# A change to a kernel

A Trainium2 kernel in raw Bass for eight cores. Each change is traced through the code before it is run; then its result is given, and at the end why.

## The inputs

From the reference program:

~~~python
kernel_name = 'mk_seq_postln_d1_jaxref_4096_555321'
def setup_inputs(seed: int = 0):
    np.random.seed(seed)
    _w = jnp.asarray
    def _L0_attn_setup():
        import jax, jax.numpy as jnp
        import numpy as np
        BLOCK_H = 32
        BLOCK_W = 32
        N_FEAT = 4096
        K_FEAT = 4096
        key = jax.random.key(seed)
        k1, k2, k3 = jax.random.split(key, 3)
        data = jax.random.normal(k1, (4, 1024, K_FEAT), dtype=jnp.float32)
        weight = jax.random.normal(k2, (N_FEAT, K_FEAT), dtype=jnp.float32) * 0.02
        nb, kb = (N_FEAT // BLOCK_H, K_FEAT // BLOCK_W)
        block_pattern = jax.random.randint(k3, (nb, kb), 0, 2, dtype=jnp.int32)
        mask = jnp.repeat(jnp.repeat(block_pattern, BLOCK_H, axis=0), BLOCK_W, axis=1)
        return {'data': data, 'weight': weight, 'mask': mask}
    _L0_attn_in = _L0_attn_setup()
    def _L0_ffn_setup():
        import jax, jax.numpy as jnp
        import numpy as np
        OUT, IN = (4096, 4096)
        PACKED = (OUT * IN + 1) // 2
        def _dequant_weight(weight_packed, scale, zero_point):
            low = (weight_packed & 15).astype(jnp.float32)
            high = (weight_packed >> 4 & 15).astype(jnp.float32)
            unpacked = jnp.stack([low, high], axis=1).reshape(-1)
            w = unpacked[:OUT * IN].reshape(OUT, IN)
            return (w - zero_point) * scale
        key = jax.random.key(seed)
        k1, k2, k3, k4, k5 = jax.random.split(key, 5)
        x = jax.random.normal(k1, (4, 2048, IN), dtype=jnp.float32)
        weight_packed = jax.random.randint(k2, (PACKED,), 0, 256, dtype=jnp.int32)
        scale = jax.random.uniform(k3, (OUT, 1), dtype=jnp.float32) * 0.01 + 0.0001
        zero_point = jax.random.uniform(k4, (OUT, 1), dtype=jnp.float32) * 8.0
        bias = jax.random.normal(k5, (OUT,), dtype=jnp.float32) * 0.02
        return {'x': x, 'weight_packed': weight_packed, 'scale': scale, 'zero_point': zero_point, 'bias': bias}
    _L0_ffn_in = _L0_ffn_setup()
    _d = {
        "L0_attn_data": _L0_attn_in["data"],
        "L0_attn_weight": _L0_attn_in["weight"],
        "L0_attn_mask": _L0_attn_in["mask"],
        "L0_ffn_weight_packed": _L0_ffn_in["weight_packed"],
        "L0_ffn_scale": _L0_ffn_in["scale"],
        "L0_ffn_zero_point": _L0_ffn_in["zero_point"],
        "L0_ffn_bias": _L0_ffn_in["bias"],
    }
    _x0 = _d["L0_attn_data"]
    _d["L0_attn_data"] = jax.random.normal(jax.random.fold_in(jax.random.key(seed), 1), (2, 4096, 4096), dtype=_x0.dtype)
    del _x0
    return _d
~~~

## The kernel

This version passes the check below.

~~~python
import numpy as np
from contextlib import ExitStack
import concourse.bass as bass
import concourse.mybir as mybir
from concourse.bass_utils import run_bass_kernel_spmd
F32 = mybir.dt.float32
BF16 = mybir.dt.bfloat16
I32 = mybir.dt.int32
AF = mybir.ActivationFunctionType
ALU = mybir.AluOpType
AX = mybir.AxisListType
N_CORES = 8
KAPPA = 0.5 ** 0.5
def build_program(D, SC):
    assert D == 4096 and SC == 1024
    C = 32
    HW = 512
    NV0 = 1
    NCG = 8
    NCH = 8
    nc = bass.Bass("TRN2", target_bir_lowering=False,
                   dynamic_dma_scratch_size=1024)
    t_xk = nc.dram_tensor("xk", [NCG, 128, 4 * SC], F32, kind="ExternalInput")
    t_w0 = nc.dram_tensor("w0", [NCG, 128, 512 * NV0], F32, kind="ExternalInput")
    t_w1 = nc.dram_tensor("w1", [C - NV0, 2, 128, 2048], F32, kind="ExternalInput")
    t_mk = nc.dram_tensor("mk", [C, 2, 128, 2048], I32, kind="ExternalInput")
    t_pk = nc.dram_tensor("pk", [NCH, 8, 64, 2048], I32, kind="ExternalInput")
    t_szb = nc.dram_tensor("szb", [NCH, 3 * HW], F32, kind="ExternalInput")
    t_sh = nc.dram_tensor("sh", [128, 1], I32, kind="ExternalInput")
    t_out = nc.dram_tensor("out", [SC, D], F32, kind="ExternalOutput")
    with ExitStack() as st_:
        E = st_.enter_context
        xbuf = E(nc.sbuf_tensor("xbuf", [128, 2 * C * HW], BF16))
        hbuf = E(nc.sbuf_tensor("hbuf", [128, 2 * C * HW], BF16))
        ring = E(nc.sbuf_tensor("ring", [128, 20480], F32))
        acc = E(nc.sbuf_tensor("acc", [128, 3072], F32))
        ones = E(nc.sbuf_tensor("ones", [128, 128], F32))
        invd = E(nc.sbuf_tensor("invd", [128, 1], F32))
        one1 = E(nc.sbuf_tensor("one1", [128, 1], F32))
        epsk = E(nc.sbuf_tensor("epsk", [128, 1], F32))
        bmr = E(nc.sbuf_tensor("bmr", [128, 2 * 2 * C], F32))
        bm = E(nc.sbuf_tensor("bm", [128, 4 * C], F32))
        shs = E(nc.sbuf_tensor("shs", [128, 1], I32))
        epsc = E(nc.sbuf_tensor("epsc", [128, 1], F32))
        mv1 = E(nc.sbuf_tensor("mv1", [128, 16], F32))
        nv1 = E(nc.sbuf_tensor("nv1", [128, 8], F32))
        rr1 = E(nc.sbuf_tensor("rr1", [128, 8], F32))
        esum = E(nc.sbuf_tensor("esum", [128, 8], F32))
        st2 = E(nc.sbuf_tensor("st2", [128, 128], F32))
        red2 = E(nc.sbuf_tensor("red2", [128, 16], F32))
        mv2 = E(nc.sbuf_tensor("mv2", [128, 16], F32))
        nv2 = E(nc.sbuf_tensor("nv2", [128, 8], F32))
        rr2 = E(nc.sbuf_tensor("rr2", [128, 8], F32))
        nm2 = E(nc.sbuf_tensor("nm2", [128, 8], F32))
        ring_bf = ring.bitcast(BF16)
        ring_i = ring.bitcast(I32)
        hst = hbuf.bitcast(F32)
        x_i = xbuf.bitcast(I32)
        x_f = xbuf.bitcast(F32)
        h_i = hbuf.bitcast(I32)
        ps = [E(nc.psum_tensor("ps%d" % i, [128, HW], F32)) for i in range(8)]
        RB_WM, RB_WR, RB_MR = 0, 32768, 57344
        def f32_at(byte, n):
            return ring[:, byte // 4: byte // 4 + n]
        def i32_at(byte, n):
            return ring_i[:, byte // 4: byte // 4 + n]
        def bf_at(byte, n):
            return ring_bf[:, byte // 2: byte // 2 + n]
        def wm_w(v, c):
            o = 4096 * (v % 4) + 128 * c
            return ring_bf[:, o: o + 128]
        def xt(h, c):
            o = C * HW * h + HW * c
            return xbuf[:, o: o + HW]
        def ht(h, v):
            o = C * HW * h + HW * v
            return hbuf[:, o: o + HW]
        def slab(v):
            return bf_at(RB_WR + 1024 * v, HW) if v < 24 else bf_at(1024 * (v - 24), HW)
        def slab4(k):
            return bf_at(RB_WR + 4096 * k, 4 * HW) if k < 6 else bf_at(4096 * (k - 6), 4 * HW)
        def hct(j, n):
            o = D * j + HW * n
            return xbuf[:, o: o + HW]
        def tmp(t):
            return f32_at(8192 + 2048 * t, HW)
        def fout(j, half):
            b = 16384 if j % 2 == 0 else RB_MR
            return f32_at(b + 8192 * half, 2048)
        def bcrow(n, r):
            o = 1536 * (n % 2) + HW * r
            return acc[:, o: o + HW]
        def acc_s(h):
            return acc[:, HW * h: HW * (h + 1)]
        def acc_q(h):
            return acc[:, SC + HW * h: SC + HW * (h + 1)]
        def acc_e(h):
            o = (4 * D * h + 3072) // 2
            return x_f[:, o: o + HW]
        def sqb(i):
            return acc[:, 2 * SC + HW * (i % 2): 2 * SC + HW * (i % 2 + 1)]
        def junk(t):
            return bf_at(8192 + 2048 * t, HW)
        mbs = tmp(3)
        def idx(v, h):
            if v < C - 4:
                return 2 * v + h
            return 2 * (C - 4) + 4 * h + (v - (C - 4))
        vh = sorted(((v, h) for v in range(C) for h in range(2)), key=lambda a: idx(*a))
        def bank1(v, h):
            return (2 * v + h) % 8
        BANK2 = (2, 4, 6, 1, 5, 7, 0, 3)
        def sem(name):
            return E(nc.semaphore(name))
        q_sh = sem("q_shift")
        q_x = [sem("q_x%d" % i) for i in range(4)]
        q_m = [sem("q_mask%d" % i) for i in range(3)]
        q_w = [sem("q_w%d" % i) for i in range(3)]
        q_pk = [sem("q_packed%d" % i) for i in range(3)]
        q_bc = [sem("q_rows%d" % i) for i in range(2)]
        q_tr = [sem("q_transposed%d" % i) for i in range(NCH)]
        q_out = [sem("q_out%d" % i) for i in range(4)]
        s_cst = sem("s_constants")
        s_az = sem("s_acc_zeroed")
        s_red = sem("s_mask_reduced")
        s_bm = sem("s_block_mask")
        s_xc = sem("s_x_cast")
        s_rt = sem("s_x_regrouped")
        s_wf = sem("s_w_masked")
        s_g1 = sem("s_gemm1")
        s_ev = sem("s_h_evicted")
        s_sq = sem("s_h_squared")
        s_as = sem("s_acc_sum")
        s_aq = sem("s_acc_squares")
        s_mb = sem("s_mean_bcast")
        s_mc = sem("s_mean_copied")
        s_st = sem("s_stats_columns")
        s_sc = sem("s_stats_scaled")
        s_nv = sem("s_negvar1")
        s_ln = sem("s_logvar1")
        s_r = sem("s_rstd1")
        s_cen = sem("s_h_centered")
        s_ea = sem("s_acc_centered")
        s_em = sem("s_centered_cols")
        s_es = sem("s_centered_sum")
        s_zs = sem("s_zero_scaled")
        s_un = sem("s_unpacked")
        s_cast = sem("s_slab_cast")
        s_slab = sem("s_slab_free")
        s_g2 = sem("s_gemm2")
        s_a, s_b, s_c, s_x2 = sem("s_epi_scale"), sem("s_epi_zero"), sem("s_epi_res"), sem("s_epi_x2")
        s_q2 = sem("s_squares2")
        s_red2, s_mv2, s_nv2 = sem("s_sums2"), sem("s_means2"), sem("s_negvar2")
        s_ln2, s_r2, s_nm2 = sem("s_logvar2"), sem("s_rstd2"), sem("s_shift2")
        s_fa, s_fv = sem("s_final_scalar"), sem("s_final_vector")
        blk = E(nc.Block())
        @blk.sync
        def _(e):
            def load_mask(i):
                if i >= 3:
                    e.wait_ge(s_red, i - 2)
                e.dma_start(out=i32_at(RB_MR + 8192 * (i % 3), 2048),
                            in_=t_mk.ap()[i // 2, i % 2]).then_inc(q_m[i % 3], 16)
            def load_x(g):
                if g >= 4:
                    e.wait_ge(s_xc, g - 3)
                e.dma_start(out=hst[:, 4096 * (g % 4): 4096 * (g % 4 + 1)],
                            in_=t_xk.ap()[g]).then_inc(q_x[g % 4], 16)
            def load_w0(g):
                if g >= 3:
                    e.wait_ge(s_wf, g - 2)
                e.dma_start(out=f32_at(RB_WR + 8192 * (g % 3), 512 * NV0),
                            in_=t_w0.ap()[g]).then_inc(q_w[g % 3], 16)
            def load_w(v, j):
                i = NCG + 2 * (v - NV0) + j
                e.wait_ge(s_wf, i - 2)
                e.dma_start(out=f32_at(RB_WR + 8192 * (i % 3), 2048),
                            in_=t_w1.ap()[v - NV0, j]).then_inc(q_w[i % 3], 16)
            def load_rows(n):
                if n < 2:
                    e.wait_ge(s_st, 2)
                    e.wait_ge(s_mb, 2)
                    e.wait_ge(s_aq, 2 * C)
                else:
                    e.wait_ge(s_x2, 8 * (n - 1))
                e.dma_start(out=acc[:, 1536 * (n % 2): 1536 * (n % 2 + 1)],
                            in_=bass.AP(t_szb, 1536 * n, [[0, 128], [1, 1536]])
                            ).then_inc(q_bc[n % 2], 16)
            def transpose_h(n):
                for h in range(2):
                    e.wait_ge(s_g1, 60 + 4 * h)
                    if n >= 6:
                        e.wait_ge(s_em, h + 1)
                    for v in range(4 * n, 4 * n + 4):
                        e.wait_ge(s_cen, C * h + v + 1)
                        dst = bass.AP(xbuf, 4 * D * h + 128 * v,
                                      [[2 * C * HW, 128], [D, 4], [1, 128]])
                        e.dma_start_transpose(out=dst, in_=ht(h, v)).then_inc(q_tr[n], 16)
            e.dma_start(out=shs[:], in_=t_sh.ap()).then_inc(q_sh, 16)
            for i in range(2 * NV0):
                load_mask(i)
            for g in range(NCG):
                load_x(g)
                load_w0(g)
            for v in range(NV0, C):
                load_mask(2 * v)
                load_mask(2 * v + 1)
                load_w(v, 0)
                load_w(v, 1)
            transpose_h(0)
            load_rows(0)
            load_rows(1)
            transpose_h(1)
            for n in range(2, NCH):
                load_rows(n)
                transpose_h(n)
            for j in range(8):
                for half in range(2):
                    if j < 7:
                        e.wait_ge(s_fa, 2 * j + half + 1)
                    elif half == 0:
                        e.wait_ge(s_fv, 1)
                    else:
                        e.wait_ge(s_fa, 15)
                    e.dma_start(out=t_out.ap()[128 * j: 128 * (j + 1),
                                               2048 * half: 2048 * (half + 1)],
                                in_=fout(j, half)).then_inc(q_out[2 * (j % 2) + half], 16)
            for i in range(4):
                e.wait_ge(q_out[i], 64)
        @blk.gpsimd
        def _(e):
            e.memset(acc[:, 0: 2 * SC], 0.0).then_inc(s_az, 1)
            e.wait_ge(s_az, 1)
            def add_stats(i):
                v, h = vh[i]
                e.wait_ge(s_ev, i + 1)
                if v > 0:
                    e.wait_ge(s_as, idx(v - 1, h) + 1)
                e.tensor_tensor(acc_s(h), acc_s(h), ht(h, v), ALU.add).then_inc(s_as, 1)
                e.wait_ge(s_sq, i + 1)
                if v > 0:
                    e.wait_ge(s_aq, idx(v - 1, h) + 1)
                e.tensor_tensor(acc_q(h), acc_q(h), sqb(i), ALU.add).then_inc(s_aq, 1)
            def add_centered(h, v):
                e.wait_ge(s_cen, C * h + v + 1)
                if v == 1:
                    e.wait_ge(s_g1, 60 + 4 * h)
                    e.tensor_tensor(acc_e(h), ht(h, 0), ht(h, 1), ALU.add).then_inc(s_ea, 1)
                else:
                    e.wait_ge(s_ea, (C - 1) * h + v - 1)
                    e.tensor_tensor(acc_e(h), acc_e(h), ht(h, v), ALU.add).then_inc(s_ea, 1)
            def scale_zero(n):
                e.wait_ge(q_bc[n % 2], 16 * (n // 2 + 1))
                e.tensor_tensor(bcrow(n, 1), bcrow(n, 1), bcrow(n, 0), ALU.mult).then_inc(s_zs, 1)
            for i in range(2 * C - 4):
                add_stats(i)
            for t in range(4):
                add_stats(2 * C - 4 + t)
                for v in range(5 * t + 1, 5 * t + 6):
                    add_centered(0, v)
            for v in range(21, C):
                add_centered(0, v)
            scale_zero(0)
            for v in range(1, C):
                add_centered(1, v)
            for n in range(1, NCH):
                scale_zero(n)
        @blk.vector
        def _(e):
            def reduce_mask(i):
                e.wait_ge(q_m[i % 3], 16 * (i // 3 + 1))
                src = i32_at(RB_MR + 8192 * (i % 3), 2048).rearrange("p (b n) -> p b n", b=2)
                e.tensor_reduce(bmr[:, 2 * i: 2 * i + 2], src, AX.X, ALU.add).then_inc(s_red, 1)
                e.wait_ge(s_red, i + 1)
                e.tensor_scalar(bm[:, 2 * i: 2 * i + 2], bmr[:, 2 * i: 2 * i + 2],
                                0.0, None, ALU.is_gt).then_inc(s_bm, 1)
            def cast_x(g):
                e.wait_ge(q_x[g % 4], 16 * (g // 4 + 1))
                dst = bass.AP(xbuf, 4 * g * HW,
                              [[2 * C * HW, 128], [HW, 4], [C * HW, 2], [1, HW]])
                src = hst[:, 4096 * (g % 4): 4096 * (g % 4 + 1)].rearrange(
                    "p (c h s) -> p c h s", h=2, s=HW)
                e.tensor_copy(dst, src).then_inc(s_xc, 1)
            def regroup_x(h, q):
                e.wait_ge(s_xc, NCG)
                o = C * HW // 2 * h + 64 * q
                pat = [[C * HW, 128], [1, 64], [HW // 2, C]]
                e.transpose(bass.AP(h_i, o, pat), bass.AP(x_i, o, pat)).then_inc(s_rt, 1)
            def evict(i):
                v, h = vh[i]
                e.wait_ge(s_g1, i + 1)
                e.wait_ge(s_rt, 4 * h + 4)
                e.tensor_tensor(ht(h, v), ps[bank1(v, h)][:, 0:HW], ht(h, v),
                                ALU.add).then_inc(s_ev, 1)
            def unpack(n, k):
                i = 8 * n + k
                e.wait_ge(q_pk[i % 3], 16 * (i // 3 + 1))
                t = i32_at(RB_MR + 8192 * (i % 3), 2048)
                e.tensor_scalar(t, t, shs[:, 0:1], 15, ALU.logical_shift_right,
                                ALU.bitwise_and).then_inc(s_un, 1)
            def center(h, v):
                if h == 0:
                    e.wait_ge(s_mb, 1)
                    m = ps[0][:, 0:HW]
                else:
                    e.wait_ge(s_mc, 1)
                    m = mbs
                if v == 0:
                    e.wait_ge(s_as, 60 + 4 * h)
                    e.wait_ge(s_sq, 60 + 4 * h)
                e.scalar_tensor_tensor(ht(h, v), ht(h, v), KAPPA, m, ALU.mult,
                                       ALU.subtract).then_inc(s_cen, 1)
            def stats1(h):
                b = ps[2] if h == 0 else ps[5]
                e.wait_ge(s_st, h + 1)
                e.tensor_copy(mv1[:, 8 * h: 8 * h + 8], b[:, 0:8]).then_inc(s_sc, 1)
                e.wait_ge(s_sc, 3 * h + 1)
                e.tensor_tensor(nv1[:, 4 * h: 4 * h + 4], mv1[:, 8 * h: 8 * h + 4],
                                mv1[:, 8 * h: 8 * h + 4], ALU.mult).then_inc(s_sc, 1)
                e.wait_ge(s_sc, 3 * h + 2)
                e.tensor_tensor(nv1[:, 4 * h: 4 * h + 4], nv1[:, 4 * h: 4 * h + 4],
                                mv1[:, 8 * h + 4: 8 * h + 8], ALU.subtract).then_inc(s_sc, 1)
            def centered_sum(h):
                e.wait_ge(s_em, h + 1)
                b = ps[BANK2[4 * h]]
                e.tensor_copy(esum[:, 4 * h: 4 * h + 4], b[:, 0:4]).then_inc(s_es, 1)
            def epi_a(n, j, t):
                i = 8 * n + j
                e.wait_ge(s_g2, i + 1)
                e.wait_ge(q_bc[n % 2], 16 * (n // 2 + 1))
                if i < 4:
                    e.wait_ge(s_cen, 2 * C)
                else:
                    e.wait_ge(s_x2, i - 3)
                    e.wait_ge(s_q2, i - 3)
                e.tensor_tensor(tmp(t), ps[BANK2[j]][:, 0:HW], bcrow(n, 0),
                                ALU.mult).then_inc(s_a, 1)
            def epi_b(n, j, t):
                e.wait_ge(s_a, 8 * n + j + 1)
                e.wait_ge(s_es, j // 4 + 1)
                e.wait_ge(s_zs, n + 1)
                e.scalar_tensor_tensor(tmp(t), bcrow(n, 1), esum[:, j: j + 1], tmp(t),
                                       ALU.mult, ALU.subtract, reverse1=True).then_inc(s_b, 1)
            def epi_c(n, j, t):
                e.wait_ge(s_b, 8 * n + j + 1)
                e.wait_ge(q_tr[n], 128)
                e.tensor_tensor(tmp(t), tmp(t), hct(j, n), ALU.add).then_inc(s_c, 1)
            def epi_x2(n, j, t):
                e.wait_ge(s_c, 8 * n + j + 1)
                e.wait_ge(s_r, j // 4 + 1)
                e.scalar_tensor_tensor(hct(j, n), tmp(t), rr1[:, j: j + 1], bcrow(n, 2),
                                       ALU.mult, ALU.add,
                                       accum_out=st2[:, 16 * j + n: 16 * j + n + 1]
                                       ).then_inc(s_x2, 1)
            def stats2(j):
                e.wait_ge(s_q2, 8 * 7 + j + 1)
                e.wait_ge(s_x2, 8 * 7 + j + 1)
                e.tensor_reduce(red2[:, 2 * j: 2 * j + 2],
                                st2[:, 16 * j: 16 * j + 16].rearrange("p (k n) -> p k n", k=2),
                                AX.X, ALU.add).then_inc(s_red2, 1)
                e.wait_ge(s_red2, j + 1)
                e.tensor_scalar(mv2[:, 2 * j: 2 * j + 2], red2[:, 2 * j: 2 * j + 2],
                                1.0 / D, None, ALU.mult).then_inc(s_mv2, 1)
                e.wait_ge(s_mv2, j + 1)
                e.scalar_tensor_tensor(nv2[:, j: j + 1], mv2[:, 2 * j: 2 * j + 1],
                                       mv2[:, 2 * j: 2 * j + 1], mv2[:, 2 * j + 1: 2 * j + 2],
                                       ALU.mult, ALU.subtract).then_inc(s_nv2, 1)
            def shift2(j):
                e.wait_ge(s_r2, j + 1)
                e.tensor_scalar(nm2[:, j: j + 1], mv2[:, 2 * j: 2 * j + 1], rr2[:, j: j + 1],
                                -1.0, ALU.mult, ALU.mult).then_inc(s_nm2, 1)
            e.memset(ones[:], KAPPA / D).then_inc(s_cst, 1)
            e.memset(invd[:], 1.0 / D).then_inc(s_cst, 1)
            e.memset(one1[:], 1.0).then_inc(s_cst, 1)
            e.memset(epsk[:], 1e-5 * KAPPA * KAPPA).then_inc(s_cst, 1)
            e.memset(epsc[:], 1e-5).then_inc(s_cst, 1)
            for i in range(2 * NV0):
                reduce_mask(i)
            for g in range(NCG):
                cast_x(g)
            regroup_x(0, 0)
            reduce_mask(2)
            reduce_mask(3)
            regroup_x(0, 1)
            regroup_x(0, 2)
            reduce_mask(4)
            reduce_mask(5)
            regroup_x(0, 3)
            regroup_x(1, 0)
            reduce_mask(6)
            reduce_mask(7)
            evict(0)
            regroup_x(1, 1)
            reduce_mask(8)
            reduce_mask(9)
            regroup_x(1, 2)
            regroup_x(1, 3)
            evict(1)
            reduce_mask(10)
            reduce_mask(11)
            evict(2)
            evict(3)
            evict(4)
            evict(5)
            for u in range(1, C - 4):
                if u > 2:
                    evict(2 * u)
                if u + 5 < C:
                    reduce_mask(2 * (u + 5))
                if u > 2:
                    evict(2 * u + 1)
                if u + 5 < C:
                    reduce_mask(2 * (u + 5) + 1)
            e.wait_ge(q_sh, 16)
            evict(56)
            evict(57)
            unpack(0, 0)
            evict(58)
            unpack(0, 1)
            unpack(0, 2)
            evict(59)
            unpack(0, 3)
            unpack(0, 4)
            unpack(0, 5)
            evict(60)
            for v in range(9):
                center(0, v)
            evict(61)
            unpack(0, 6)
            unpack(0, 7)
            for v in range(9, 18):
                center(0, v)
            evict(62)
            stats1(0)
            for v in range(18, 27):
                center(0, v)
            evict(63)
            for v in range(27, C):
                center(0, v)
            stats1(1)
            for v in range(C):
                center(1, v)
            for n in range(NCH - 1):
                if n > 0:
                    for t in range(4):
                        epi_a(n - 1, 4 + t, t)
                unpack(n + 1, 0)
                unpack(n + 1, 1)
                unpack(n + 1, 2)
                if n == 1:
                    centered_sum(1)
                if n > 0:
                    for t in range(4):
                        epi_b(n - 1, 4 + t, t)
                    for t in range(4):
                        epi_c(n - 1, 4 + t, t)
                    for t in range(4):
                        epi_x2(n - 1, 4 + t, t)
                for t in range(4):
                    epi_a(n, t, t)
                unpack(n + 1, 3)
                if n == 0:
                    centered_sum(0)
                for t in range(4):
                    epi_b(n, t, t)
                unpack(n + 1, 4)
                for t in range(4):
                    epi_c(n, t, t)
                unpack(n + 1, 5)
                for t in range(4):
                    epi_x2(n, t, t)
                unpack(n + 1, 6)
                unpack(n + 1, 7)
            for t in range(4):
                epi_a(NCH - 2, 4 + t, t)
            for t in range(4):
                epi_b(NCH - 2, 4 + t, t)
            for t in range(4):
                epi_c(NCH - 2, 4 + t, t)
            for t in range(4):
                epi_x2(NCH - 2, 4 + t, t)
            n = NCH - 1
            for j in range(8):
                epi_a(n, j, j % 4)
                epi_b(n, j, j % 4)
                epi_c(n, j, j % 4)
                epi_x2(n, j, j % 4)
                stats2(j)
                shift2(j)
            e.wait_ge(s_nm2, 8)
            e.wait_ge(q_out[2], 48)
            e.tensor_scalar(fout(7, 0), xbuf[:, 7 * D: 7 * D + 2048], rr2[:, 7:8], nm2[:, 7:8],
                            ALU.mult, ALU.add).then_inc(s_fv, 1)
        @blk.scalar
        def _(e):
            def mask_w0(cg):
                e.wait_ge(q_w[cg % 3], 16 * (cg // 3 + 1))
                e.wait_ge(s_bm, 2 * NV0)
                for v in range(NV0):
                    for b in range(4):
                        src = f32_at(RB_WR + 8192 * (cg % 3) + 512 * (4 * v + b), 128
                                     ).rearrange("p (c n) -> p c n", n=32)
                        dst = bass.AP(ring_bf, 4096 * v + 512 * cg + 32 * b,
                                      [[40960, 128], [128, 4], [1, 32]])
                        i = e.mul(dst, src, bm[:, 4 * v + b: 4 * v + b + 1])
                i.then_inc(s_wf, 1)
            def mask_w(v):
                if v >= 4:
                    e.wait_ge(s_g1, 2 * (v - 4) + 2)
                e.wait_ge(s_bm, 2 * v + 2)
                for j in range(2):
                    w = NCG + 2 * (v - NV0) + j
                    e.wait_ge(q_w[w % 3], 16 * (w // 3 + 1))
                    for b in range(4):
                        src = f32_at(RB_WR + 8192 * (w % 3) + 2048 * b, 512
                                     ).rearrange("p (c n) -> p c n", n=32)
                        dst = bass.AP(ring_bf, 4096 * (v % 4) + 2048 * j + 32 * b,
                                      [[40960, 128], [128, 16], [1, 32]])
                        i = e.mul(dst, src, bm[:, 4 * v + b: 4 * v + b + 1])
                    i.then_inc(s_wf, 1)
            def square(i):
                v, h = vh[i]
                e.wait_ge(s_ev, i + 1)
                if i >= 2:
                    e.wait_ge(s_aq, i - 1)
                e.activation(sqb(i), ht(h, v), AF.Square).then_inc(s_sq, 1)
            def load_packed(i):
                if i < 3:
                    e.wait_ge(s_red, 2 * C)
                else:
                    e.wait_ge(s_cast, i - 2)
                e.dma_start(out=i32_at(RB_MR + 8192 * (i % 3), 2048),
                            in_=bass.AP(t_pk, i * 64 * 2048,
                                        [[2048, 64], [0, 2], [1, 2048]])
                            ).then_inc(q_pk[i % 3], 16)
            def cast(n, k):
                i = 8 * n + k
                e.wait_ge(s_un, i + 1)
                if n == 0:
                    e.wait_ge(s_wf, NCG + 2 * (C - NV0))
                    if k >= 6:
                        e.wait_ge(s_g1, 61)
                elif k < 7:
                    e.wait_ge(s_slab, 7 * (n - 1) + k + 1)
                else:
                    e.wait_ge(s_g2, 8 * n)
                e.copy(slab4(k), i32_at(RB_MR + 8192 * (i % 3), 2048)).then_inc(s_cast, 1)
                if i + 3 < 8 * NCH:
                    load_packed(i + 3)
            def rstd1(h):
                e.wait_ge(s_sc, 3 * h + 3)
                e.activation(nv1[:, 4 * h: 4 * h + 4], nv1[:, 4 * h: 4 * h + 4], AF.Ln,
                             bias=epsk[:], scale=-KAPPA * KAPPA).then_inc(s_ln, 1)
                e.wait_ge(s_ln, h + 1)
                e.activation(rr1[:, 4 * h: 4 * h + 4], nv1[:, 4 * h: 4 * h + 4], AF.Exp,
                             scale=-0.5).then_inc(s_r, 1)
            def square2(n, j):
                e.wait_ge(s_x2, 8 * n + j + 1)
                e.activation(junk(j % 4), hct(j, n), AF.Square,
                             accum_out=st2[:, 16 * j + 8 + n: 16 * j + 9 + n]).then_inc(s_q2, 1)
            e.wait_ge(s_cst, 5)
            for cg in range(NCG):
                mask_w0(cg)
            for v in range(NV0, 5):
                mask_w(v)
            for u in range(C - 5):
                square(2 * u)
                square(2 * u + 1)
                if u + 5 < C:
                    mask_w(u + 5)
            for i in range(3):
                load_packed(i)
            square(54)
            square(55)
            square(56)
            square(57)
            cast(0, 0)
            square(58)
            cast(0, 1)
            cast(0, 2)
            square(59)
            for k in range(3, 6):
                cast(0, k)
            square(60)
            square(61)
            cast(0, 6)
            cast(0, 7)
            square(62)
            rstd1(0)
            square(63)
            e.wait_ge(s_mb, 2)
            e.copy(mbs, ps[3][:, 0:HW]).then_inc(s_mc, 1)
            rstd1(1)
            for n in range(NCH - 1):
                if n > 0:
                    for t in range(4):
                        square2(n - 1, 4 + t)
                for k in range(6):
                    cast(n + 1, k)
                for t in range(4):
                    square2(n, t)
                cast(n + 1, 6)
                cast(n + 1, 7)
            for t in range(4):
                square2(NCH - 2, 4 + t)
            for j in range(8):
                square2(NCH - 1, j)
                e.wait_ge(s_nv2, j + 1)
                e.activation(nv2[:, j: j + 1], nv2[:, j: j + 1], AF.Ln,
                             bias=epsc[:], scale=-1.0).then_inc(s_ln2, 1)
                e.wait_ge(s_ln2, j + 1)
                e.activation(rr2[:, j: j + 1], nv2[:, j: j + 1], AF.Exp,
                             scale=-0.5).then_inc(s_r2, 1)
                e.wait_ge(s_nm2, j + 1)
                for half in range(2):
                    if j == 7 and half == 0:
                        continue
                    if j == 1:
                        e.wait_ge(s_cast, 64)
                    if j >= 2:
                        e.wait_ge(q_out[2 * (j % 2) + half], 16 * (j // 2))
                    o = D * j + 2048 * half
                    e.activation(fout(j, half), xbuf[:, o: o + 2048], AF.Identity,
                                 bias=nm2[:, j: j + 1], scale=rr2[:, j: j + 1]).then_inc(s_fa, 1)
        @blk.tensor
        def _(e):
            def g1(v, c, h):
                i = e.matmul(ps[bank1(v, h)][:, 0:HW], wm_w(v, c), xt(h, c),
                             start=(c == 0), stop=(c == C - 1), skip_group_check=True)
                if c == C - 1:
                    i.then_inc(s_g1, 1)
            def run1(v, h):
                if v >= 4:
                    e.wait_ge(s_ev, idx(v - 4, h) + 1)
                for c in range(C):
                    if h == 0 and c % 16 == 0:
                        e.wait_ge(s_wf, NCG + 2 * (v - NV0) + c // 16 + 1)
                    g1(v, c, h)
            def mean_bcast(h):
                e.wait_ge(s_as, 60 + 4 * h)
                e.matmul(ps[3 * h][:, 0:HW], ones[:], acc_s(h), start=True, stop=True,
                         skip_group_check=True).then_inc(s_mb, 1)
            def stat_cols(h):
                b = ps[2] if h == 0 else ps[5]
                e.wait_ge(s_aq, 60 + 4 * h)
                for k in range(2):
                    for j in range(4):
                        o = SC * k + HW * h + 128 * j
                        i = e.matmul(b[:, 4 * k + j: 4 * k + j + 1], acc[:, o: o + 128],
                                     invd[:, 0:1], start=True, stop=True,
                                     skip_group_check=True)
                i.then_inc(s_st, 1)
            def sum_cols(h):
                b = ps[BANK2[4 * h]]
                e.wait_ge(s_ea, (C - 1) * (h + 1))
                e.wait_ge(s_a, 4 * h + 1)
                for j in range(4):
                    i = e.matmul(b[:, j: j + 1], acc_e(h)[:, 128 * j: 128 * (j + 1)],
                                 one1[:], start=True, stop=True, skip_group_check=True)
                i.then_inc(s_em, 1)
            def g2(n, j, v):
                h = j // 4
                o = C * HW * h + HW * v + 128 * (j % 4)
                i = e.matmul(ps[BANK2[j]][:, 0:HW], hbuf[:, o: o + 128], slab(v),
                             start=(v == 0), stop=(v == C - 1), skip_group_check=True)
                if v == C - 1:
                    i.then_inc(s_g2, 1)
                return i
            e.wait_ge(s_cst, 5)
            for cg in range(NCG):
                e.wait_ge(s_xc, cg + 1)
                e.wait_ge(s_wf, cg + 1)
                if cg < NCG - 1:
                    for c in range(4 * cg, 4 * cg + 4):
                        for v in range(NV0):
                            for h in range(2):
                                g1(v, c, h)
                else:
                    for v in range(NV0):
                        for h in range(2):
                            for c in range(4 * cg, 4 * cg + 4):
                                g1(v, c, h)
            for i in range(2 * NV0, 61):
                run1(*vh[i])
            mean_bcast(0)
            run1(*vh[61])
            stat_cols(0)
            run1(*vh[62])
            run1(*vh[63])
            for n in range(NCH - 1):
                for g in range(2):
                    for v in range(C):
                        if g == 0 and v % 4 == 0:
                            e.wait_ge(s_cast, 8 * n + v // 4 + 1)
                        if n == 0:
                            e.wait_ge(s_cen, C * g + v + 1)
                        for t in range(4):
                            j = 4 * g + t
                            if v == 0:
                                if n > 0:
                                    e.wait_ge(s_a, 8 * (n - 1) + j + 1)
                                    if n == 1 and t == 0:
                                        e.wait_ge(s_es, g + 1)
                                elif g == 0:
                                    e.wait_ge(s_sc, 1)
                                    e.wait_ge(s_ev, 61)
                                else:
                                    e.wait_ge(s_sc, 4)
                                    e.wait_ge(s_ev, 64)
                                    e.wait_ge(s_mc, 1)
                            i = g2(n, j, v)
                        if g == 1 and v % 4 == 3 and v < C - 1:
                            i.then_inc(s_slab, 1)
                        if n == 0 and g == 0 and v == 5:
                            mean_bcast(1)
                        if n == 0 and g == 0 and v == 9:
                            stat_cols(1)
                        if n == 0 and g == 1 and v == 8:
                            sum_cols(0)
                        if n == 1 and g == 0 and v == 16:
                            sum_cols(1)
            n = NCH - 1
            for j in range(8):
                e.wait_ge(s_a, 8 * (n - 1) + j + 1)
                for v in range(C):
                    if j == 0 and v % 4 == 0:
                        e.wait_ge(s_cast, 8 * n + v // 4 + 1)
                    g2(n, j, v)
    return nc
def host_prepare(D, SC, x, W, mask, packed, scale, zp, bias, n_cores):
    C = 32
    p = np.arange(128)
    kbp = 4 * (p % 32) + p // 32
    w5 = W.reshape(32, 4, 32, 128, 32)[:, :, :, kbp, :]
    w0 = np.ascontiguousarray(
        w5[0:1].reshape(1, 4, 32, 128, 8, 4).transpose(4, 3, 0, 1, 5, 2)).reshape(8, 128, 512)
    w1 = np.ascontiguousarray(
        w5[1:].reshape(31, 4, 32, 128, 2, 16).transpose(0, 4, 3, 1, 5, 2)).reshape(31, 2, 128, 2048)
    m5 = mask.astype(np.int32, copy=False).reshape(32, 2, 2, 32, 128, 32)[:, :, :, :, kbp, :]
    mk = np.ascontiguousarray(m5.transpose(0, 1, 4, 2, 5, 3)).reshape(32, 2, 128, 2048)
    pk = np.ascontiguousarray(
        packed.reshape(8, 512, 8, 4, 64).transpose(0, 2, 4, 3, 1)).reshape(8, 8, 64, 2048)
    szb = np.ascontiguousarray(
        np.stack([scale.reshape(8, 512), zp.reshape(8, 512), bias.reshape(8, 512)], axis=1)
    ).reshape(8, 1536).astype(np.float32, copy=False)
    sh = np.ascontiguousarray(((np.arange(128) % 2) * 4).astype(np.int32).reshape(128, 1))
    shared = dict(w0=w0, w1=w1, mk=mk, pk=pk, szb=szb, sh=sh)
    in_maps = []
    for cix in range(n_cores):
        xT = x[SC * cix: SC * (cix + 1)].T
        m = dict(shared)
        m["xk"] = np.ascontiguousarray(
            xT.reshape(128, 8, 4, SC)[kbp].transpose(1, 0, 2, 3)).reshape(8, 128, 4 * SC)
        in_maps.append(m)
    return in_maps
def kernel(L0_attn_data, L0_attn_weight, L0_attn_mask, L0_ffn_weight_packed,
           L0_ffn_scale, L0_ffn_zero_point, L0_ffn_bias):
    D = L0_attn_weight.shape[0]
    B, S, _ = L0_attn_data.shape
    SC = B * S // N_CORES
    x = np.ascontiguousarray(np.asarray(L0_attn_data, dtype=np.float32).reshape(B * S, D))
    in_maps = host_prepare(
        D, SC, x, np.asarray(L0_attn_weight, np.float32),
        np.asarray(L0_attn_mask), np.asarray(L0_ffn_weight_packed, np.int32),
        np.asarray(L0_ffn_scale, np.float32), np.asarray(L0_ffn_zero_point, np.float32),
        np.asarray(L0_ffn_bias, np.float32), N_CORES)
    nc = build_program(D, SC)
    res = run_bass_kernel_spmd(nc, in_maps, core_ids=list(range(N_CORES)))
    out = np.concatenate([np.asarray(res.results[c]["out"]) for c in range(N_CORES)], axis=0)
    return out.reshape(B, S, D)
~~~

## The check

Each version is built for the chip and then run in the instruction-level simulator with its race detector on. The run must end, and the outputs must be finite and agree with the reference within bounds. A version can fail by a data race, a semaphore race, a deadlock, NaN or inf, wrong values, a read of memory that it has not written, or a refusal by the build. The simulator fills memory that was never written with NaN and refuses most reads of bytes that still belong to an earlier tile. The race detector takes semaphore waits and drains, with what follows from them, as order. Queue order serves between TensorE's matmuls and transposes, except in the row-tile case below; on another engine it does not order a compute instruction's write after an earlier compute instruction's read, whatever the distance. It also counts as data races, when nothing orders them, two engines on one PSUM bank and 32-partition quadrant, reads included; two matmuls from different row tiles of one tiling mode into one bank and quadrant; and two Pool instructions in which different Q7 cores both read or both write the same 16 partitions, the cores being counted from each operand's start partition. A wait on an engine's compute instruction covers its earlier compute instructions. Most reads of SBUF or PSUM bytes last written under another tensor's name are refused, padding included.

## Change 1, to the kernel above

~~~diff
--- before.py
+++ after.py
@@ -82,6 +82,15 @@
         def hct(j, n):
             o = D * j + HW * n
             return xbuf[:, o: o + HW]
+        def x2_cols(j, c0, cn):
+            return xbuf[:, D * j + c0: D * j + c0 + cn]
+        def h_tok(h, v, j):
+            o = C * HW * h + HW * v + 128 * j
+            return hbuf[:, o: o + 128]
+        def acc_tok(o, j):
+            return acc[:, o + 128 * j: o + 128 * (j + 1)]
+        def stg_at(k):
+            return 24576 // 2 + 2048 * (k % 2)
         def tmp(t):
             return f32_at(8192 + 2048 * t, HW)
         def fout(j, half):
@@ -97,11 +106,12 @@
         def acc_e(h):
             o = (4 * D * h + 3072) // 2
             return x_f[:, o: o + HW]
+        def acc_e_tok(h, j):
+            return acc_e(h)[:, 128 * j: 128 * (j + 1)]
         def sqb(i):
             return acc[:, 2 * SC + HW * (i % 2): 2 * SC + HW * (i % 2 + 1)]
         def junk(t):
             return bf_at(8192 + 2048 * t, HW)
-        mbs = tmp(3)
         def idx(v, h):
             if v < C - 4:
                 return 2 * v + h
@@ -118,7 +128,7 @@
         q_w = [sem("q_w%d" % i) for i in range(3)]
         q_pk = [sem("q_packed%d" % i) for i in range(3)]
         q_bc = [sem("q_rows%d" % i) for i in range(2)]
-        q_tr = [sem("q_transposed%d" % i) for i in range(NCH)]
+        q_tr = [sem("q_token_order%d" % i) for i in range(2 * NCH)]
         q_out = [sem("q_out%d" % i) for i in range(4)]
         s_cst = sem("s_constants")
         s_az = sem("s_acc_zeroed")
@@ -133,7 +143,6 @@
         s_as = sem("s_acc_sum")
         s_aq = sem("s_acc_squares")
         s_mb = sem("s_mean_bcast")
-        s_mc = sem("s_mean_copied")
         s_st = sem("s_stats_columns")
         s_sc = sem("s_stats_scaled")
         s_nv = sem("s_negvar1")
@@ -144,6 +153,7 @@
         s_em = sem("s_centered_cols")
         s_es = sem("s_centered_sum")
         s_zs = sem("s_zero_scaled")
+        s_tp = sem("s_h_blocks_turned")
         s_un = sem("s_unpacked")
         s_cast = sem("s_slab_cast")
         s_slab = sem("s_slab_free")
@@ -186,16 +196,20 @@
                 e.dma_start(out=acc[:, 1536 * (n % 2): 1536 * (n % 2 + 1)],
                             in_=bass.AP(t_szb, 1536 * n, [[0, 128], [1, 1536]])
                             ).then_inc(q_bc[n % 2], 16)
-            def transpose_h(n):
-                for h in range(2):
-                    e.wait_ge(s_g1, 60 + 4 * h)
-                    if n >= 6:
-                        e.wait_ge(s_em, h + 1)
-                    for v in range(4 * n, 4 * n + 4):
-                        e.wait_ge(s_cen, C * h + v + 1)
-                        dst = bass.AP(xbuf, 4 * D * h + 128 * v,
-                                      [[2 * C * HW, 128], [D, 4], [1, 128]])
-                        e.dma_start_transpose(out=dst, in_=ht(h, v)).then_inc(q_tr[n], 16)
+            def move_h(n, h):
+                k = 2 * n + h
+                e.wait_ge(s_tp, k + 1)
+                if n >= 6:
+                    e.wait_ge(s_em, h + 1)
+                o = stg_at(k)
+                for a in range(4):
+                    for b in range(4):
+                        e.dma_start(
+                            out=xbuf[32 * b: 32 * b + 32, 4 * D * h: 4 * D * (h + 1)].rearrange(
+                                "p (u n a w) -> p u n a w", u=4, n=NCH, a=4)[:, :, n, a, :],
+                            in_=ring_bf[32 * a: 32 * a + 32, o: o + 2048].rearrange(
+                                "p (u b w) -> p u b w", u=4, b=4)[:, :, b, :]
+                            ).then_inc(q_tr[k], 16)
             e.dma_start(out=shs[:], in_=t_sh.ap()).then_inc(q_sh, 16)
             for i in range(2 * NV0):
                 load_mask(i)
@@ -207,13 +221,15 @@
                 load_mask(2 * v + 1)
                 load_w(v, 0)
                 load_w(v, 1)
-            transpose_h(0)
             load_rows(0)
             load_rows(1)
-            transpose_h(1)
-            for n in range(2, NCH):
-                load_rows(n)
-                transpose_h(n)
+            move_h(0, 0)
+            move_h(0, 1)
+            for n in range(1, NCH):
+                move_h(n, 0)
+                if n >= 2:
+                    load_rows(n)
+                move_h(n, 1)
             for j in range(8):
                 for half in range(2):
                     if j < 7:
@@ -254,12 +270,11 @@
                 e.tensor_tensor(bcrow(n, 1), bcrow(n, 1), bcrow(n, 0), ALU.mult).then_inc(s_zs, 1)
             for i in range(2 * C - 4):
                 add_stats(i)
+            cuts = (1, 6, 11, 12, C)
             for t in range(4):
                 add_stats(2 * C - 4 + t)
-                for v in range(5 * t + 1, 5 * t + 6):
+                for v in range(cuts[t], cuts[t + 1]):
                     add_centered(0, v)
-            for v in range(21, C):
-                add_centered(0, v)
             scale_zero(0)
             for v in range(1, C):
                 add_centered(1, v)
@@ -299,17 +314,24 @@
                 e.tensor_scalar(t, t, shs[:, 0:1], 15, ALU.logical_shift_right,
                                 ALU.bitwise_and).then_inc(s_un, 1)
             def center(h, v):
-                if h == 0:
-                    e.wait_ge(s_mb, 1)
-                    m = ps[0][:, 0:HW]
-                else:
-                    e.wait_ge(s_mc, 1)
-                    m = mbs
+                e.wait_ge(s_mb, h + 1)
+                m = ps[3 * h][:, 0:HW]
                 if v == 0:
                     e.wait_ge(s_as, 60 + 4 * h)
                     e.wait_ge(s_sq, 60 + 4 * h)
                 e.scalar_tensor_tensor(ht(h, v), ht(h, v), KAPPA, m, ALU.mult,
                                        ALU.subtract).then_inc(s_cen, 1)
+            def turn_h(n, h):
+                k = 2 * n + h
+                e.wait_ge(s_cen, C * h + 4 * n + 4)
+                if k < 2:
+                    e.wait_ge(s_g1, 2 * C)
+                else:
+                    e.wait_ge(q_tr[k - 2], 256)
+                e.transpose(bass.AP(ring_bf, stg_at(k), [[40960, 128], [32, 4], [128, 16], [1, 32]]),
+                            bass.AP(hbuf, C * HW * h + HW * 4 * n,
+                                    [[2 * C * HW, 128], [512, 4], [32, 16], [1, 32]])
+                            ).then_inc(s_tp, 1)
             def stats1(h):
                 b = ps[2] if h == 0 else ps[5]
                 e.wait_ge(s_st, h + 1)
@@ -343,7 +365,7 @@
                                        ALU.mult, ALU.subtract, reverse1=True).then_inc(s_b, 1)
             def epi_c(n, j, t):
                 e.wait_ge(s_b, 8 * n + j + 1)
-                e.wait_ge(q_tr[n], 128)
+                e.wait_ge(q_tr[2 * n + j // 4], 256)
                 e.tensor_tensor(tmp(t), tmp(t), hct(j, n), ALU.add).then_inc(s_c, 1)
             def epi_x2(n, j, t):
                 e.wait_ge(s_c, 8 * n + j + 1)
@@ -438,8 +460,10 @@
             for v in range(27, C):
                 center(0, v)
             stats1(1)
+            turn_h(0, 0)
             for v in range(C):
                 center(1, v)
+            turn_h(0, 1)
             for n in range(NCH - 1):
                 if n > 0:
                     for t in range(4):
@@ -456,6 +480,7 @@
                         epi_c(n - 1, 4 + t, t)
                     for t in range(4):
                         epi_x2(n - 1, 4 + t, t)
+                    turn_h(n, 1)
                 for t in range(4):
                     epi_a(n, t, t)
                 unpack(n + 1, 3)
@@ -471,6 +496,7 @@
                     epi_x2(n, t, t)
                 unpack(n + 1, 6)
                 unpack(n + 1, 7)
+                turn_h(n + 1, 0)
             for t in range(4):
                 epi_a(NCH - 2, 4 + t, t)
             for t in range(4):
@@ -480,6 +506,7 @@
             for t in range(4):
                 epi_x2(NCH - 2, 4 + t, t)
             n = NCH - 1
+            turn_h(n, 1)
             for j in range(8):
                 epi_a(n, j, j % 4)
                 epi_b(n, j, j % 4)
@@ -489,7 +516,7 @@
                 shift2(j)
             e.wait_ge(s_nm2, 8)
             e.wait_ge(q_out[2], 48)
-            e.tensor_scalar(fout(7, 0), xbuf[:, 7 * D: 7 * D + 2048], rr2[:, 7:8], nm2[:, 7:8],
+            e.tensor_scalar(fout(7, 0), x2_cols(7, 0, 2048), rr2[:, 7:8], nm2[:, 7:8],
                             ALU.mult, ALU.add).then_inc(s_fv, 1)
         @blk.scalar
         def _(e):
@@ -588,8 +615,6 @@
             square(62)
             rstd1(0)
             square(63)
-            e.wait_ge(s_mb, 2)
-            e.copy(mbs, ps[3][:, 0:HW]).then_inc(s_mc, 1)
             rstd1(1)
             for n in range(NCH - 1):
                 if n > 0:
@@ -615,12 +640,14 @@
                 for half in range(2):
                     if j == 7 and half == 0:
                         continue
+                    if j == 0 and half == 1:
+                        e.wait_ge(q_tr[14], 256)
+                        e.wait_ge(q_tr[15], 256)
                     if j == 1:
                         e.wait_ge(s_cast, 64)
                     if j >= 2:
                         e.wait_ge(q_out[2 * (j % 2) + half], 16 * (j // 2))
-                    o = D * j + 2048 * half
-                    e.activation(fout(j, half), xbuf[:, o: o + 2048], AF.Identity,
+                    e.activation(fout(j, half), x2_cols(j, 2048 * half, 2048), AF.Identity,
                                  bias=nm2[:, j: j + 1], scale=rr2[:, j: j + 1]).then_inc(s_fa, 1)
         @blk.tensor
         def _(e):
@@ -645,8 +672,8 @@
                 e.wait_ge(s_aq, 60 + 4 * h)
                 for k in range(2):
                     for j in range(4):
-                        o = SC * k + HW * h + 128 * j
-                        i = e.matmul(b[:, 4 * k + j: 4 * k + j + 1], acc[:, o: o + 128],
+                        i = e.matmul(b[:, 4 * k + j: 4 * k + j + 1],
+                                     acc_tok(SC * k + HW * h, j),
                                      invd[:, 0:1], start=True, stop=True,
                                      skip_group_check=True)
                 i.then_inc(s_st, 1)
@@ -655,13 +682,12 @@
                 e.wait_ge(s_ea, (C - 1) * (h + 1))
                 e.wait_ge(s_a, 4 * h + 1)
                 for j in range(4):
-                    i = e.matmul(b[:, j: j + 1], acc_e(h)[:, 128 * j: 128 * (j + 1)],
+                    i = e.matmul(b[:, j: j + 1], acc_e_tok(h, j),
                                  one1[:], start=True, stop=True, skip_group_check=True)
                 i.then_inc(s_em, 1)
             def g2(n, j, v):
                 h = j // 4
-                o = C * HW * h + HW * v + 128 * (j % 4)
-                i = e.matmul(ps[BANK2[j]][:, 0:HW], hbuf[:, o: o + 128], slab(v),
+                i = e.matmul(ps[BANK2[j]][:, 0:HW], h_tok(h, v, j % 4), slab(v),
                              start=(v == 0), stop=(v == C - 1), skip_group_check=True)
                 if v == C - 1:
                     i.then_inc(s_g2, 1)
@@ -707,7 +733,8 @@
                                 else:
                                     e.wait_ge(s_sc, 4)
                                     e.wait_ge(s_ev, 64)
-                                    e.wait_ge(s_mc, 1)
+                                    if t == 3:
+                                        e.wait_ge(s_cen, 2 * C)
                             i = g2(n, j, v)
                         if g == 1 and v % 4 == 3 and v < C - 1:
                             i.then_inc(s_slab, 1)
@@ -717,7 +744,7 @@
                             stat_cols(1)
                         if n == 0 and g == 1 and v == 8:
                             sum_cols(0)
-                        if n == 1 and g == 0 and v == 16:
+                        if n == 1 and g == 0 and v == 22:
                             sum_cols(1)
             n = NCH - 1
             for j in range(8):
@@ -739,9 +766,10 @@
     m5 = mask.astype(np.int32, copy=False).reshape(32, 2, 2, 32, 128, 32)[:, :, :, :, kbp, :]
     mk = np.ascontiguousarray(m5.transpose(0, 1, 4, 2, 5, 3)).reshape(32, 2, 128, 2048)
     pk = np.ascontiguousarray(
-        packed.reshape(8, 512, 8, 4, 64).transpose(0, 2, 4, 3, 1)).reshape(8, 8, 64, 2048)
+        packed.reshape(8, 4, 4, 32, 8, 4, 64).transpose(0, 4, 6, 5, 2, 1, 3)
+    ).reshape(8, 8, 64, 2048)
     szb = np.ascontiguousarray(
-        np.stack([scale.reshape(8, 512), zp.reshape(8, 512), bias.reshape(8, 512)], axis=1)
+        np.stack([scale.reshape(-1), zp.reshape(-1), bias.reshape(-1)]).reshape(3, 8, 4, 4, 32).transpose(1, 0, 3, 2, 4)
     ).reshape(8, 1536).astype(np.float32, copy=False)
     sh = np.ascontiguousarray(((np.arange(128) % 2) * 4).astype(np.int32).reshape(128, 1))
     shared = dict(w0=w0, w1=w1, mk=mk, pk=pk, szb=szb, sh=sh)
@@ -767,4 +795,5 @@
     nc = build_program(D, SC)
     res = run_bass_kernel_spmd(nc, in_maps, core_ids=list(range(N_CORES)))
     out = np.concatenate([np.asarray(res.results[c]["out"]) for c in range(N_CORES)], axis=0)
-    return out.reshape(B, S, D)
+    out = out.reshape(B * S, 8, 4, 4, 32).transpose(0, 1, 3, 2, 4)
+    return np.ascontiguousarray(out).reshape(B, S, D)
~~~

### Trace

1. Hunks in order.
- Helpers `x2_cols`, `h_tok`, `acc_tok`, `acc_e_tok` rename slices; `stg_at(k)` is new; `mbs` is gone.
- `q_tr` grows from 8 to 16 semaphores; `s_mc` goes, `s_tp` comes.
- Sync: `transpose_h` becomes `move_h(n, h)`, 16 plain DMAs from `ring_bf` to `xbuf`; row loads are reordered.
- Pool: `cuts` reschedules `add_centered(0, v)`.
- Vector: `center` reads `ps[3*h]`; `turn_h` is added in five places; `epi_c` waits on `q_tr[2n + j//4]`.
- Scalar: the mean copy goes; two `q_tr` waits come before `fout(0,1)`.
- TensorE: `s_mc` becomes `s_cen >= 2*C` at t == 3; `sum_cols(1)` moves from v = 16 to 22.
- Host: `pk`, `szb` and the output are permuted.

2. Where does the staging lie? `24576 // 2 + 2048*(k % 2)` in bf16 gives bytes 24576..28672 and 28672..32768. That is masked-weight slot 3 (v % 4 == 3), and also `fout(even, 1)`. Slabs use 0..8192 and 32768..57344, tmp and junk 8192..16384, `fout(even, 0)` 16384..24576. Only slot 3 and `fout(even, 1)` are neighbours in time. For k < 2, `e.wait_ge(s_g1, 2 * C)` waits for all 64 GEMM1 groups; TensorE had waited on `s_wf`, so the scalar writes lie behind it too.

3. Staging reuse: k = 2 waits `q_tr[0] >= 256`, where 16 DMAs of 16 give exactly 256. Those DMAs waited `s_tp >= 1`, so the earlier Vector write is ordered as well. k = 15 waits `q_tr[13]`. The DMA page warns that partial counts of DMAs sharing one semaphore prove nothing; every wait here is for the full total, so that does not bite.

4. Does `fout(0,1)` overwrite a staging slot still being read? The scalar waits `q_tr[14]` and `q_tr[15]` at 256; k = 12 and 13 precede by `turn_h`'s waits. Later even j wait on `q_out`. No conflict.

5. `turn_h` addressing. Input dims: v step 512 (4), token block step 32 (16), 32 tokens. Output dims: 32*v, 128*block, 32. After 32x32 block transposes, partition 32a+i at 512u + 128b + 32v + j holds feature 128(4n+v)+32a+j of token 128u+32b+i. The Trainium skill's VectorE page says this engine transposes 32x32 blocks only, SBUF to SBUF, which is what this consumes: partition block a stays in a. Shapes match at [128,4,16,32], 2048 elements, so u = 3, b = 3, v = 3 ends at 1536+384+96+32 = 2048.

6. `move_h` addressing. Source `(u b w)` at b, from partitions 32a; destination partitions 32b, `(u n a w)`: u*4096 + 512n + 128a + w, w = 32v + j. So token partition 32b+i in tile j = 4h+u is right, and the column order within 512 is (a, v, j). The 16 destinations are disjoint; partition is dim 0 on both sides; the last run is 256 bytes.

7. Does the host use the same order? `pk`: axes n, v, a, j, k, 4, 64 go to n, k, 64, 4, a, v, j. The contraction axes keep their old order; output features become (a, v, j). `szb`: (3, n, v, a, j) to (n, 3, a, v, j). Output: (tok, n, a, v, j) to (tok, n, v, a, j). All inverse-consistent. LayerNorm sums are indifferent to column order.

8. `xbuf` before the moves: the `s_g1` wait was removed from sync. `turn_h(0,0)` waits `s_g1 >= 64`, and sync waits `s_tp >= 1`, so GEMM1's reads and Vector's `regroup_x` reads are behind. `acc_e(h)` occupies columns 3072..4096 of tile 4h, which are n = 6 and 7; `if n >= 6: e.wait_ge(s_em, h + 1)` remains. n = 5 ends at 3072.

9. Mean in PSUM. `center(1, v)` reads `ps[3]` under `s_mb >= 2`; one PSUM tensor input, legal. Who writes bank 3 next? BANK2[7] = 3, so j = 7, g = 1, t = 3, guarded at v = 0 by `s_cen >= 2*C`. Bank 0 belongs to j = 6; at g = 1, v = 0 the wait `s_cen >= C*g+v+1` is 33, covering every `center(0, v)`. Before `mean_bcast(1)`, `s_as >= 64` implies all evictions. Banks are exclusive throughout.

10. Could that new TensorE wait close a cycle? center(1) needs `s_mb 2` (g = 0, v = 5), `s_as`/`s_sq` 64, and `stats1(1)` before it needs `s_st 2` (g = 0, v = 9). All lie in g = 0. `turn_h(0,0)` needs only `s_g1 64`, issued before GEMM2. No cycle.

11. Pool cuts: t = 0 takes v 1..5, t = 1 6..10, t = 2 11, t = 3 12..31, all 31. Before `add_stats(61)` it needs `center(0,5)`, issued after evict(60) and before evict(61); before 62, `center(0,10)`, issued after evict(61) and before evict(62); before 63, v = 11. None depends on a later eviction. `s_ea` still climbs one by one.

12. Vector loop, first trip: (0,0), (0,1) turned; n = 0 ends with (1,0); n = 1 turns (1,1) after `epi_x2(0,7)`, then (2,0). So k increases by one and `s_tp` matches. `turn_h(1,0)` needs `q_tr[0]`, already awaited by `epi_c(0,·)`; sync issued `move_h(0,0)` after both row loads, whose conditions are g = 0 events. Middle, n = 3: `move_h(3,0)` follows `turn_h(3,0)` at the end of trip 2, then `load_rows(3)` waits `s_x2 >= 16`, met in trip 2, and `epi_a(3,0)` runs in trip 3. Last: `turn_h(7,0)` ends trip 6, `load_rows(7)` waits 48, `turn_h(7,1)` follows `epi_x2(6,7)`, and `epi_c(7,4)` waits `q_tr[15]`. Ordered everywhere.

13. `sum_cols(1)` at v = 22: needs `s_a >= 5`, issued by Vector at the top of trip 1, before `centered_sum(1)`. TensorE reaches v = 22 with `s_cast >= 14`, that is `cast(1,5)`, which needs `s_slab` 6 from n = 0 and unpack(1,5). Bank 5 has been read by `epi_a(0,4)` and is not rewritten until `s_es >= 2`. Closed.

14. Removed copy: `tmp(3)` no longer holds the mean. Its first write in `epi_a` waits `s_cen 64`, behind GEMM1. No remaining line names `s_mc` or `mbs`. Row loads still wait for `s_st`, `s_mb`, `s_aq`.

15. `turn_h` reads `hbuf` after `s_cen >= C*h+4n+4`; nothing writes `hbuf` after centering. Sixteen `q_tr` semaphores leave the total under the 256 on the core, of which some are reserved. SBUF does not grow.

16. Forecast: no fault found. The riskiest new access is the staging in weight slot 3, closed by `e.wait_ge(s_g1, 2 * C)`, `e.wait_ge(q_tr[k - 2], 256)` and the two waits before `fout(0,1)`. What remains is the builder's view of a bf16 transpose over three free dims, on which the printed lines raise no objection. The version is expected to pass.

Verdict before the run: it passes the check (chance of passing: 88 in 100).

### Result

The version passed the check. It also gave the right result on a Trainium2 chip.

## Why change 1 passed

A near version failed with a data race:

~~~text
RaceCondition: Single-core race (core 0)
WRITE(ring) without proper synchronization with prior op READ(ring) that updates q_token_order15 to 16, but this WRITE only waited on q_token_order15 >= 0. The prior op is SDMA packets on HWDGE queue of SP (qSPDynamicHW) engines 0,1,2,3,4,5,6,7,8,9,10,11,12,13,14,15 (#391 on engine 0).
Prior Instruction I-601 :  SP DMACopy out=[dt.bfloat16@xbuf_set+19968:[[32768, 32], [4096, 4], [1, 128]]] in=[dt.bfloat16@ring_set+14336:[[40960, 32], [512, 4], [1, 128]]] queue=qSPDynamicHW mode=Copy oob_is_err=True cce_op=AluOpType.bypass single_packet=False ant_dge_precooked=False  update:S[q_token_order15]+=16
[cut]
~~~

From that version to this one:

~~~diff
--- before.py
+++ after.py
@@ -641,4 +641,7 @@
                     if j == 7 and half == 0:
                         continue
+                    if j == 0 and half == 1:
+                        e.wait_ge(q_tr[14], 256)
+                        e.wait_ge(q_tr[15], 256)
                     if j == 1:
                         e.wait_ge(s_cast, 64)
~~~

The most fragile place is the turned-block staging in `ring`. `stg_at(k)` gives bytes 24576 to 28672 for even k and 28672 to 32768 for odd k. `fout(j, 1)` for even j covers that whole range.

The near version lacked the two `q_tr` waits, and its message names a WRITE(ring) unordered with a DMA read at `ring_set+14336`. That offset is `stg_at(15)`. The destination `xbuf_set+19968` is 16384 + 3584, so h = 1, n = 7: `move_h(7, 1)`. The cut message does not name the writer; it is likely `fout(0, 1)`.

Before that activation the scalar engine waits `s_nm2 >= 1`. By then Vector has passed `epi_c(7, 0)`, which waits `q_tr[14]`, but `q_tr[15]` is first awaited at j = 4. So `e.wait_ge(q_tr[15], 256)` is the line that orders the overwrite after all 16 moves; the `q_tr[14]` wait repeats an order already there.

The wait closes no cycle: `turn_h(7, 1)` precedes Vector's last j loop. That the DMA's completion count is what orders it comes from the DMA page and the message.

Earlier reuse is held by `e.wait_ge(q_tr[k - 2], 256)`, first use by `e.wait_ge(s_g1, 2 * C)`.

The trace in hindsight. The forecast was right. Step 4 decided it, with steps 2 and 3: it asked whether `fout(0,1)` overwrites staging still being read and closed that with the two waits.

Step 10 is false in "`turn_h(0,0)` needs only `s_g1 64`": it also waits `s_cen >= 4`, from C * 0 + 4 * 0 + 4. Those four centerings come earlier on Vector, so the conclusion stands.

The other recounted numbers hold: 256 per `q_tr`, 33 at g = 1, `s_cast` 14 at v = 20, and `s_x2` 16 and 48. The result settles the open doubt of step 16: the build accepts the bf16 transpose over three free dims, and the chip run gave the right result.

To carry over. When a DMA's staging shares bytes with a later output buffer, check that the first writer of that buffer waits for the full completion count of every last DMA read, including those which other engines await only later.
